# A change to a kernel

A Trainium2 kernel in raw Bass. Each change is traced through the code before it is run; then its result is given, and at the end why.

## The inputs

From the reference program:

~~~python
kernel_name = 'mk_recurrent_d2_jaxref_r8_63f2a5'
~~~

The reference program's inputs, by name, type and shape:

~~~text
L0_attn_x: float32 [2, 1024, 512]
L0_attn_Wq: float32 [512, 16, 32]
L0_attn_bq: float32 [16, 32]
L0_attn_Wk: float32 [512, 16, 8]
L0_attn_bk: float32 [16, 8]
L0_attn_Wv: float32 [512, 16, 8]
L0_attn_bv: float32 [16, 8]
L0_ffn_gate_w: float32 [513, 3]
L0_ffn_gate_b: float32 [3]
L0_ffn_w1: float32 [3, 512, 512]
L0_ffn_b1: float32 [3, 512]
L0_ffn_w2: float32 [3, 512, 512]
L0_ffn_b2: float32 [3, 512]
L1_attn_Wq: float32 [512, 512]
L1_attn_Wk: float32 [128, 512]
L1_attn_Wv: float32 [128, 512]
L1_attn_Wo: float32 [512, 512]
L1_ffn_qweight_gu: uint32 [64, 2752]
L1_ffn_qzeros_gu: uint32 [4, 344]
L1_ffn_scales_gu: float32 [4, 2752]
L1_ffn_g_idx_gu: int32 [512]
L1_ffn_qweight_down: uint32 [172, 512]
L1_ffn_qzeros_down: uint32 [10, 64]
L1_ffn_scales_down: float32 [10, 512]
L1_ffn_g_idx_down: int32 [1376]
~~~

## The kernel

This version passes the check below. Parts that the changes do not touch are left out, as marked.

~~~python
from contextlib import ExitStack
import concourse.bass as bass
from concourse import mybir
F32 = mybir.dt.float32
F32R = mybir.dt.float32r
U32 = mybir.dt.uint32
I32 = mybir.dt.int32
ALU = mybir.AluOpType
ACT = mybir.ActivationFunctionType
AX = mybir.AxisListType
P = 128
B, T, E = 2, 1024, 512
TOKENS = B * T
TILES = TOKENS // P
# ... lines 15 to 17 left out
KT = E // P
D, H, HKV = 16, 32, 8
G = H // HKV
EXPERTS = 3
EPS = 1e-5
QKV = 3 * D * HKV + EXPERTS + 1
NB = D * HKV
# ... lines 25 to 31 left out
def layer0(nc, x, Wq, bq, Wk, bk, Wv, bv, gate_w, gate_b, w1, b1, w2, b2, ident_d, strength_d, x1_d):
    with ExitStack() as ctx:
        def sb(name, shape, dt=F32):
            return ctx.enter_context(nc.sbuf_tensor(name, shape, dt))
        def sem(name):
            return ctx.enter_context(nc.semaphore(name))
        SL, UB, WB, AB = 2, 3, 3, 3
        NF = SL * KT
        BT = TILES // B
        QB = 3 * NB
        BR = 32 + EXPERTS
        w1h, w1l = sb("w1h", [P, SL, KT, E], F32R), sb("w1l", [P, SL, KT, E], F32R)
        w2h, w2l = sb("w2h", [P, SL, KT, E], F32R), sb("w2l", [P, SL, KT, E], F32R)
        wst = sb("wst", [P, WB, KT, E])
        w3h, w3l = sb("w3h", [P, KT, QKV], F32R), sb("w3l", [P, KT, QKV], F32R)
        b2r = sb("b2r", [BR, E], F32R)
        b2on = sb("b2on", [BR, B, SL, P], F32R)
        b1_sb, b1m = sb("b1_sb", [P, EXPERTS, KT]), sb("b1m", [P, B, SL, 2, KT])
        ident, ones = sb("ident", [P, P]), sb("ones", [P, P])
        mean_var, stats = sb("mean_var", [P, TILES, 2]), sb("stats", [P, TILES, 6])
        nmean, rstd, nmr = sb("nmean", [P, TILES]), sb("rstd", [P, TILES]), sb("nmr", [P, TILES])
        neg_half, veps = sb("neg_half", [P, TILES]), sb("veps", [P, TILES])
        abs_sum, strength, weighed = sb("abs_sum", [P, TILES]), sb("strength", [P, 2, TILES]), sb("weighed", [P, 2, TILES])
        bias_row = sb("bias_row", [P, B, QKV])
        lrow = sb("lrow", [1, B, 3 * EXPERTS])
        means, ratio = sb("means", [P, 2]), sb("ratio", [P, 1])
        logits0, ge, rank = sb("logits0", [P, EXPERTS]), sb("ge", [P, EXPERTS]), sb("rank", [P, EXPERTS])
        sel = sb("sel", [P, 2, EXPERTS])
        msk, oh = sb("msk", [P, B, SL, 2]), sb("oh", [P, B, SL, EXPERTS])
        idx = sb("idx", [1, B, SL], I32)
        prods, sel_slot = sb("prods", [P, 2, SL, EXPERTS]), sb("sel_slot", [P, B, 2, SL])
        em, emo, msel = sb("em", [BR, EXPERTS]), sb("emo", [BR, SL, EXPERTS]), sb("msel", [BR, SL])
        xb = sb("xb", [P, UB, TPC, E])
        xn = sb("xn", [P, 2, E])
        xth, xtl = sb("xth", [P, KT, CH], F32R), sb("xtl", [P, KT, CH], F32R)
        t0 = sb("t0", [P, 2, CH])
        ah, al = sb("ah", [P, AB, CH], F32R), sb("al", [P, AB, CH], F32R)
        qkv = sb("qkv", [P, TPC, QKV])
        moe = sb("moe", [P, TPC, E])
        pa, pb = sb("pa", [P, D, D, HKV]), sb("pb", [P, D, HKV, D])
        sc, at = sb("sc", [P, D, D]), sb("at", [P, D, D])
        so = sb("so", [P, D, HKV])
        s_sb = sb("s_sb", [P, TPC, D, HKV])
        gl, gexp = sb("gl", [P, TPC, EXPERTS]), sb("gexp", [P, TPC, EXPERTS])
        gt = sb("gt", [P, 6, TPC])
        coef, coef2 = sb("coef", [P, TPC, SL]), sb("coef2", [P, TPC, SL])
        bank = ctx.enter_context(nc.psum_tensor("bank", [P, 8, 512], F32))
        smax = bank[:, 1, 0:D]
        rsum = bank[:, 1, D:3 * D].rearrange("p (u d) -> p u d", u=2)
        b2f = t0[0:BR, 0]
        qst, w3f = wst[:, WB - 1], flat(wst[:, 1])[:, 0:KT * QKV].rearrange("p (k q) -> p k q", k=KT)
        pa_row = pa[:, :, :, :].rearrange("p a b c -> p (a b c)")
        gwr, junk = pa_row[0:1, 0:E * EXPERTS], pa_row[0:1, E * EXPERTS:(E + 1) * EXPERTS + E - EXPERTS]
# ... lines 85 to 96 stand in the diff
        weighed_done, ratio_ps, routed, masked = (sem(n) for n in ("weighed_done", "ratio_ps", "routed", "masked"))
        hi_done, w1_ready, w2_ready = sem("hi_done"), sem("w1_ready"), sem("w2_ready")
        xn_ready, tp_ready, xth_ready, xtl_ready = sem("xn_ready"), sem("tp_ready"), sem("xth_ready"), sem("xtl_ready")
        qkv_ps, qkv_ready = sem("qkv_ps"), sem("qkv_ready")
        p1_done, redA, sc_ready, exp_done, p2_done, redB = (sem(n) for n in ("p1_done", "redA", "sc_ready", "exp_done", "p2_done", "redB"))
        gl_ready, gexp_ready, coef_ready = sem("gl_ready"), sem("gexp_ready"), sem("coef_ready")
        f1_ps, act_ready, sum_ready, split_ready = (sem(n) for n in ("f1_ps", "act_ready", "sum_ready", "split_ready"))
        f2_step, moe_first, moe_ready = sem("f2_step"), sem("moe_first"), sem("moe_ready")
        gate_ready, x1_ready = sem("gate_ready"), sem("x1_ready")
        x1v = x1_d.rearrange("(c t p) e -> p c t e", p=P, t=TPC)
        xv = x.rearrange("b (c t p) e -> p (b c) t e", p=P, t=TPC)
        def piece(c):
            return (xb[:, 0], xb[:, 1], xb[:, 2], moe[:, :, :])[c]
        def piece_in(c):
            return (xin[0], xin[1], xin[2], x3_in)[c]
        def turn_bank(t):
            return bank[:, (0, 2, 0, 3)[t]]
        def project_bank(t):
            return bank[:, (0, 2, 3, 0)[t]]
        def router_bank(b):
            return bank[:, (5, 0)[b]]
        block = ctx.enter_context(nc.Block())
        @block.sync
        def _(sp):
            for c in range(2):
                sp.dma_start(xb[:, c], xv[:, c]).then_inc(xin[c], 16)
            sp.dma_start(qst, Wq.rearrange("(k p) d h -> p k (d h)", p=P)).then_inc(qkv_in, 16)
            sp.dma_start(w3f[:, :, NB:2 * NB], Wk.rearrange("(k p) d h -> p k (d h)", p=P)).then_inc(qkv_in, 16)
            sp.dma_start(w3f[:, :, 2 * NB:3 * NB], Wv.rearrange("(k p) d h -> p k (d h)", p=P)).then_inc(qkv_in, 16)
# ... lines 126 to 131 stand in the diff
            sp.wait_ge(routed, 1)
            first = [sp.value_load(idx[0:1, 0, s:s + 1], min_val=0, max_val=EXPERTS - 1) for s in range(SL)]
            weights(0, first[0])
            sp.wait_ge(w3_lo, 1)
            weights(1, first[0])
            weights(2, first[1])
            sp.wait_ge(w1_ready, 1)
            weights(3, first[1])
            sp.wait_ge(routed, 2)
            second = [sp.value_load(idx[0:1, 1, s:s + 1], min_val=0, max_val=EXPERTS - 1) for s in range(SL)]
            sp.wait_ge(w2_ready, 1)
            weights(4, second[0])
            sp.wait_ge(w1_ready, 2)
            weights(5, second[0])
            sp.wait_ge(w2_ready, 2)
            weights(6, second[1])
            for c in range(CHUNKS):
                u = c % UB
                sp.wait_ge(x1_ready, (c + 1) * TPC)
                sp.dma_start(x1v[:, c], xb[:, u]).then_inc(xout[u], 16)
                if c == 0:
                    sp.wait_ge(xout[0], 16)
                    sp.dma_start(xb[:, 0], xv[:, UB]).then_inc(xin[0], 16)
                    sp.wait_ge(w1_ready, 3)
                    weights(7, second[1])
            sp.wait_ge(xout[0], 32)
            sp.wait_ge(xout[1], 16)
            sp.wait_ge(xout[2], 16)
        @block.gpsimd
        def _(pool):
            pool.memset(ones[:, :], 1.0)
            pool.memset(neg_half[:, :], -0.5)
            pool.memset(w3f[:, :, QKV - 1:QKV], 0.0)
            pool.memset(bias_row[:, :, QKV - 1:QKV], 0.0)
            pool.memset(oh[:, :, :, :], 0.0)
            pool.drain().then_inc(consts, 1)
            def scales(c):
                tiles = slice(c * TPC, c * TPC + TPC)
                pool.wait_ge(mean_done, c + 1)
                pool.tensor_scalar(veps[:, tiles], mean_var[:, tiles, 1], EPS, None, ALU.add)
                pool.drain()
                pool.tensor_tensor(rstd[:, tiles], veps[:, tiles], neg_half[:, tiles], ALU.pow)
                pool.drain()
                pool.tensor_tensor(nmr[:, tiles], nmean[:, tiles], rstd[:, tiles], ALU.mult).then_inc(rstd_done, 1)
            def low_part_w2(n):
                pool.wait_ge(hi_done, n + 1)
                s = n % 4 // 2
                pool.tensor_tensor(w2l[:, s], wst[:, n % WB], w2h[:, s].bitcast(F32), ALU.subtract).then_inc(w2_ready, 1)
            def scores(c, t):
                i = c * TPC + t
                pool.wait_ge(qkv_ready, i + 1)
                if i > 0:
                    pool.wait_ge(redA, i)
                q = qkv[:, t, 0:NB].rearrange("p (d o h) -> p d o h", o=1, h=HKV).broadcast_to([P, D, D, HKV])
                k = qkv[:, t, NB:2 * NB].rearrange("p (o e h) -> p o e h", o=1, h=HKV).broadcast_to([P, D, D, HKV])
                pool.tensor_tensor(pa[:, :, :, :], q, k, ALU.mult).then_inc(p1_done, 1)
            def mix(c, t):
                i = c * TPC + t
                pool.wait_ge(exp_done, i + 1)
# ... lines 191 to 202 stand in the diff
            scores(0, 0)
            low_part_w2(1)
            scales(3)
            pool.wait_ge(abs_done, 3 * TPC)
            for c in range(CHUNKS):
                if c > 0:
                    scores(c, 0)
                for t in range(TPC):
                    if t + 1 < TPC:
                        scores(c, t + 1)
                    mix(c, t)
                    if t == 0 and c % 2 == 0:
                        low_part_w2(4 * (c // 2) + 3)
                if c == 1:
                    low_part_w2(5)
        @block.scalar
        def _(act):
            act.dma_start(ident[:, :], ident_d).then_inc(ident_in, 16)
            act.dma_start(gwr, gate_w[0:E].rearrange("(o a) e -> o (a e)", o=1)).then_inc(row_in, 16)
            act.dma_start(bqr, bq.rearrange("(o d) h -> o (d h)", o=1)).then_inc(row_in, 16)
            act.dma_start(brow[:, NB:2 * NB], bk.rearrange("(o d) h -> o (d h)", o=1)).then_inc(row_in, 16)
            act.dma_start(brow[:, 2 * NB:3 * NB], bv.rearrange("(o d) h -> o (d h)", o=1)).then_inc(row_in, 16)
# ... lines 225 to 231 stand in the diff
                act.wait_ge(piece_in(c), 16)
                act.wait_ge(mean_done, c + 1)
                for t in range(TPC):
                    k = c * TPC + t
                    if c < 2 and t % 2 == 0:
                        act.drain()
                    to = (bank[:, 6 + t % 2], bank[:, 6 + t % 2], magnitude[:, t], moe[:, t])[c]
                    act.activation(to, piece(c)[:, t], ACT.Abs, bias=nmean[:, k:k + 1],
                                   accum_out=abs_sum[:, k:k + 1]).then_inc(abs_done, 1)
            def first_token(b):
                k = b * BT
                act.wait_ge(rstd_done, 2 * b + 1)
                if b > 0:
                    act.wait_ge(lrow_ready, b)
                act.activation(x0n, piece(2 * b)[0:1, 0], ACT.Identity, bias=nmr[0:1, k:k + 1],
                               scale=rstd[0:1, k:k + 1]).then_inc(x0_ready, 1)
            def normalize(c, t):
                k = c * TPC + t
                if t == 0:
                    act.wait_ge(xin[c % UB], 16 * (c // UB + 1))
                    act.wait_ge(rstd_done, c + 1)
                if k >= 2:
                    act.wait_ge(tp_ready, k - 1)
                act.activation(xn[:, t % 2], xb[:, c % UB, t], ACT.Identity, bias=nmr[:, k:k + 1],
                               scale=rstd[:, k:k + 1]).then_inc(xn_ready, 1)
            def high_part_x(c, t):
                if c > 0 and t == 0:
                    act.wait_ge(f1_ps, c * NF)
                act.wait_ge(tp_ready, c * TPC + t + 1)
                act.activation(xth[:, :, t * P:t * P + P], turn_bank(t).rearrange("p (k q) -> p k q", k=KT),
                               ACT.Copy).then_inc(xth_ready, 1)
            def high_part_w(n):
                s = n % 4 // 2
                act.wait_ge(w_in[n % WB], 16 * (n // WB + 1))
                if n >= 4:
                    last = NF + s * KT + KT
                    act.wait_ge((f1_ps, f2_step)[n % 2], last)
                act.activation((w1h, w2h)[n % 2][:, s], wst[:, n % WB], ACT.Copy).then_inc(hi_done, 1)
            def functions(c, m):
                g, b, s, n = c * NF + m, c // 2, m // KT, m % KT
                act.wait_ge(f1_ps, g + 1)
                if g >= 2:
                    act.wait_ge(sum_ready, g - 1)
                for i, f in enumerate((ACT.Tanh, (ACT.Silu, ACT.Gelu)[s])):
                    to = (t0[:, m % 2], bank[:, 2 + m % 2])[i]
                    mm = act.activation(to, bank[:, 2 + m % 2], f, bias=b1m[:, b, s, i, n:n + 1], scale=msk[:, b, s, i:i + 1])
                mm.then_inc(act_ready, 1)
            def gate_silu(c, t):
                act.wait_ge(moe_ready, c * TPC + t + 1)
                if c + 1 < CHUNKS:
                    act.wait_ge(qkv_ready, (c + 2) * TPC)
                if t >= 1:
                    act.wait_ge(x1_ready, c * TPC + t)
                act.activation(bank[:, 0], moe[:, t], ACT.Silu).then_inc(gate_ready, 1)
            def exponentials(c, t):
                i = c * TPC + t
                act.wait_ge(sc_ready, i + 1)
                if i > 0:
                    act.wait_ge(p2_done, i)
                act.activation(at[:, :, :], sc[:, :, :], ACT.Exp, scale=D ** -0.5).then_inc(exp_done, 1)
            def first_slot(c):
                act.wait_ge(f2_step, c * NF + KT)
                act.wait_ge(coef_ready, c + 1)
                for t in range(TPC):
                    act.activation(moe[:, t], bank[:, 4 + t], ACT.Copy, scale=coef[:, t, 0:1]).then_inc(moe_first, 1)
            magnitudes(0)
            first_token(0)
            magnitudes(1)
            normalize(0, 0)
# ... lines 301 to 316 stand in the diff
            magnitudes(2)
            for c in range(CHUNKS):
                for m in range(NF):
                    if m == 0:
                        act.wait_ge(masked, 2 + c // 2)
                    functions(c, m)
                    if m == 5:
                        first_slot(c)
                    if c == 0 and m in (0, 1):
                        high_part_w(2 + m)
                    if c == 0 and m == 2:
                        magnitudes(3)
                    if c == 1 and m in (4, 6):
                        high_part_w(4 + (m - 4) // 2)
                    if c == 2 and m in (0, 1):
                        high_part_w(6 + m)
                    if c > 0 and m < TPC:
                        gate_silu(c - 1, m)
                    if m == 1:
                        act.wait_ge(gl_ready, c + 1)
                        act.activation(gexp[:, :, :], gl[:, :, :], ACT.Exp).then_inc(gexp_ready, 1)
                        exponentials(c, 0)
                    if m in (2, 4, 6):
                        exponentials(c, m // 2)
                    if c + 1 < CHUNKS and m in (5, 6):
                        normalize(c + 1, m - 5)
                if c + 1 < CHUNKS:
                    high_part_x(c + 1, 0)
                    normalize(c + 1, 2)
                    high_part_x(c + 1, 1)
                    normalize(c + 1, 3)
                    high_part_x(c + 1, 2)
                    high_part_x(c + 1, 3)
            for t in range(TPC):
                gate_silu(CHUNKS - 1, t)
        @block.vector
        def _(dve):
            def statistics(c):
                tiles = range(c * TPC, c * TPC + TPC)
                dve.wait_ge(piece_in(c), 16)
                for t in tiles:
                    dve.bn_stats(stats[:, t], piece(c)[:, t - c * TPC])
# ... lines 359 to 364 left out
            def low_part_x(c, t):
                dve.wait_ge(xth_ready, c * TPC + t + 1)
                dve.tensor_tensor(xtl[:, :, t * P:t * P + P], turn_bank(t).rearrange("p (k q) -> p k q", k=KT),
                                  xth[:, :, t * P:t * P + P].bitcast(F32), ALU.subtract).then_inc(xtl_ready, 1)
            def low_part_w1(n):
                dve.wait_ge(hi_done, n + 1)
                s = n % 4 // 2
                dve.tensor_tensor(w1l[:, s], wst[:, n % WB], w1h[:, s].bitcast(F32), ALU.subtract).then_inc(w1_ready, 1)
            def token_logits(b):
                gview = gwr.rearrange("p (a e) -> p e a", e=EXPERTS)
                dve.wait_ge(x0_ready, b + 1)
                for e in range(EXPERTS):
# ... lines 377 to 379 left out
            def weigh(b):
# ... lines 381 to 385 left out
                for k in range(2):
                    dve.tensor_tensor(weighed[:, k, tiles], strength[:, k, tiles], abs_sum[:, tiles], ALU.mult)
                dve.drain().then_inc(weighed_done, 1)
            def route(b):
# ... lines 390 to 392 left out
                dve.tensor_copy(logits0[:, :], at_bank[:, 2 * BT:2 * BT + EXPERTS])
                dve.tensor_copy(ge[:, :], at_bank[:, 2 * BT + 2 * EXPERTS:2 * BT + 3 * EXPERTS])
# ... lines 395 to 402 left out
                gates = bias_row[:, b, QB:QB + EXPERTS]
                dve.scalar_tensor_tensor(out=gates, in0=at_bank[:, 2 * BT + EXPERTS:2 * BT + 2 * EXPERTS],
# ... lines 405 to 412 left out
                dve.tensor_tensor(rank[:, 1:2], ge[:, 0:1], ge[:, 2:3], ALU.subtract)
# ... lines 414 to 424 left out
            def masks(b):
# ... lines 426 to 432 left out
                for s, e in enumerate((2, 1)):
                    dve.tensor_scalar(b1m[:, b, s, 0], b1_sb[:, 0], msk[:, b, s, 0:1], None, ALU.mult)
                    dve.tensor_scalar(b1m[:, b, s, 1], b1_sb[:, e], msk[:, b, s, 1:2], None, ALU.mult)
                dve.drain()
                for i in range(2):
                    dve.tensor_tensor(prods[:, i], oh[:, b], sel[:, i:i + 1].broadcast_to([P, SL, EXPERTS]), ALU.mult)
                dve.tensor_tensor(emo[:, :, :], oh[0:BR, b], em[:, :].rearrange("p (o e) -> p o e", o=1).broadcast_to([BR, SL, EXPERTS]),
# ... lines 440 to 444 left out
                for s in range(SL):
                    dve.tensor_scalar(b2on[:, b, s], ones[0:BR, :], msel[:, s:s + 1], None, ALU.mult)
                dve.drain().then_inc(masked, 1)
            def projected(c, t):
                i = c * TPC + t
                dve.wait_ge(qkv_ps, i + 1)
                dve.tensor_tensor(qkv[:, t], project_bank(t)[:, 0:QKV], bias_row[:, c // 2], ALU.add).then_inc(qkv_ready, 1)
            def scores(c, t):
# ... lines 453 to 457 left out
                dve.tensor_tensor(sc[:, :, :], sc[:, :, :], smax.rearrange("p (d o) -> p d o", o=1).broadcast_to([P, D, D]),
                                  ALU.subtract).then_inc(sc_ready, 1)
# ... lines 460 to 464 left out
            def mix(c, t):
# ... lines 466 to 468 left out
                dve.tensor_tensor(s_sb[:, t], so[:, :, :], rsum[:, t % 2].rearrange("p (d o) -> p d o", o=1).broadcast_to([P, D, HKV]),
                                  ALU.mult)
            def gate_shift(c):
                lg = qkv[:, :, QB:QB + EXPERTS]
                dve.tensor_reduce(gt[:, 0], lg, AX.X, ALU.max)
                dve.drain()
                dve.tensor_tensor(gl[:, :, :], lg, gt[:, 0].rearrange("p (t o) -> p t o", o=1).broadcast_to([P, TPC, EXPERTS]),
                                  ALU.subtract).then_inc(gl_ready, 1)
            def gate(c):
# ... lines 478 to 480 left out
                dve.tensor_tensor(gt[:, 1], gexp[:, :, 0], gexp[:, :, 1], ALU.max)
                dve.tensor_tensor(gt[:, 2], gexp[:, :, 0], gexp[:, :, 1], ALU.min)
                dve.drain()
                dve.tensor_tensor(gt[:, 3], gt[:, 1], gexp[:, :, 2], ALU.min)
                dve.tensor_tensor(gt[:, 4], gt[:, 1], gexp[:, :, 2], ALU.max)
                dve.drain()
                dve.tensor_tensor(gt[:, 5], gt[:, 3], gt[:, 2], ALU.max)
                dve.scalar_tensor_tensor(out=gt[:, 0], in0=gt[:, 0], scalar=1e-8, in1=gt[:, 4], op0=ALU.mult, op1=ALU.add)
                dve.drain()
                dve.tensor_tensor(gt[:, 0], gt[:, 0], gt[:, 5], ALU.add)
                dve.drain()
                dve.reciprocal(gt[:, 1], gt[:, 0])
                dve.drain()
                dve.tensor_tensor(gt[:, 4], gt[:, 4], gt[:, 1], ALU.mult)
                dve.tensor_tensor(gt[:, 5], gt[:, 5], gt[:, 1], ALU.mult)
                dve.drain()
                for i, dst in enumerate((coef, coef2)):
                    val = gt[:, 4 + i].rearrange("p (t o) -> p t o", o=1).broadcast_to([P, TPC, SL])
                    dve.tensor_tensor(dst[:, :, :], val, sel_slot[:, b, i:i + 1].broadcast_to([P, TPC, SL]), ALU.mult)
                dve.drain()
                dve.tensor_tensor(coef[:, :, :], coef[:, :, :], coef2[:, :, :], ALU.add).then_inc(coef_ready, 1)
            def sum_functions(c, m):
                dve.wait_ge(act_ready, c * NF + m + 1)
                dve.tensor_tensor(bank[:, 2 + m % 2], bank[:, 2 + m % 2], t0[:, m % 2], ALU.add).then_inc(sum_ready, 1)
            def low_part_a(c, m):
                g = c * NF + m
                if g >= AB:
                    dve.wait_ge(f2_step, g - AB + 1)
                dve.drain()
                dve.tensor_copy(ah[:, g % AB], bank[:, 2 + m % 2])
                dve.drain()
                dve.tensor_tensor(al[:, g % AB], bank[:, 2 + m % 2], ah[:, g % AB].bitcast(F32), ALU.subtract).then_inc(split_ready, 1)
            def second_slot(c):
                dve.wait_ge(moe_first, (c + 1) * TPC)
                dve.wait_ge(f2_step, (c + 1) * NF)
                for t in range(TPC):
                    dve.scalar_tensor_tensor(out=moe[:, t], in0=bank[:, 4 + t], scalar=coef[:, t, 1:2],
                                             in1=moe[:, t], op0=ALU.mult, op1=ALU.add).then_inc(moe_ready, 1)
            def finish(c, t):
                dve.wait_ge(gate_ready, c * TPC + t + 1)
                m4 = bank[:, 0].rearrange("p (a g) -> p a g", g=G)
                s4 = s_sb[:, t].rearrange("p d (h o) -> p (d h) o", o=1).broadcast_to([P, NB, G])
                dve.tensor_tensor(m4, m4, s4, ALU.mult)
# ... lines 524 to 530 stand in the diff
                dve.tensor_tensor(b2r[32:BR], b2f[32:BR], b2r[32:BR].bitcast(F32), ALU.subtract)
            dve.memset(b2f, 0.0)
            dve.drain().then_inc(masked, 1)
            statistics(0)
            statistics(1)
            dve.wait_ge(row_in, 16 * (4 + 2 * B))
            token_logits(0)
# ... lines 538 to 544 stand in the diff
            route(0)
            low_part_x(0, 2)
            low_part_x(0, 3)
            dve.tensor_reduce(brow[:, 0:NB], bqr.rearrange("p (d g) -> p d g", g=G), AX.X, ALU.add)
            dve.drain().then_inc(row_ready, 1)
            second_biases()
# ... lines 551 to 557 stand in the diff
            projected(0, 1)
            low_part_w1(0)
            token_logits(1)
            projected(0, 2)
            projected(0, 3)
            for c in range(CHUNKS):
                if c > 0:
                    for t in range(3):
                        projected(c, t)
                if c > 0:
                    scores(c, 0)
                    projected(c, 3)
                dve.drain()
                for m in range(NF):
                    sum_functions(c, m)
                    low_part_a(c, m)
                    if m == NF - 1 and c + 1 < CHUNKS:
                        low_part_x(c + 1, 0)
                        low_part_x(c + 1, 1)
                    if m == 0:
                        gate_shift(c)
                    if c > 0 and m < TPC:
                        finish(c - 1, m)
                    if m == 1:
                        sums(c, 0)
                    if m in (1, 3, 5):
                        scores(c, (m + 1) // 2)
                    if m in (2, 4, 6):
                        mix(c, m // 2 - 1)
                        sums(c, m // 2)
                    if m == 3:
                        gate(c)
                    if c == 0 and m == 0:
                        statistics(3)
                        scores(0, 0)
                    if c == 0 and m == 1:
                        low_part_w1(2)
                    if c == 0 and m == 4:
                        weigh(1)
                    if c == 0 and m == 6:
                        route(1)
                        masks(1)
# ... lines 600 to 611 left out
        def _(pe):
# ... lines 613 to 622 left out
            def project(c):
                for t in range(TPC):
# ... lines 625 to 629 left out
                    for k in range(KT):
                        mm = three(pe, project_bank(t)[:, 0:QKV], xth[:, k, t * P:t * P + P], xtl[:, k, t * P:t * P + P],
                                   w3h[:, k], w3l[:, k], k == 0, k == KT - 1)
                    mm.then_inc(qkv_ps, 1)
            def router(b):
                pe.wait_ge(lrow_ready, b + 1)
                pe.matmul(router_bank(b)[:, 2 * BT:2 * BT + 3 * EXPERTS], ones[0:1, :], lrow[0:1, b], start=True, stop=True).then_inc(lrow_ps, 1)
# ... lines 637 to 667 left out
            pe.wait_ge(ident_in, 16)
# ... lines 669 to 675 left out
            pe.matmul(bank[:, 4, 0:QB], ones[0:1, :], brow, start=True, stop=True).then_inc(row_ps, 1)
            pe.wait_ge(w3_lo, 1)
            project(0)
            pe.wait_ge(masked, 2)
# ... lines 680 to 705 left out
QKT = 2 * NB + E
NG = B * HKV
NBITS, PACK = 4, 8
def layer1_projections(nc, Wq, Wk, Wv, ident_d, rotate_d, cos_d, sin_d, x1_d, q_scr, k_scr, xth, xtl, v_all,
                       qz_gu, sc_gu, gi_gu, qz_d, sc_d, gi_d, shift_d, lane_shift_d, row_d, s_gu_scr, z_gu_scr, gi_scr,
                       hot_gu, hot_d, sd, zd, lane_shift, lent):
    with ExitStack() as ctx:
        def sb(name, shape, dt=F32):
            return ctx.enter_context(nc.sbuf_tensor("c_" + name, shape, dt))
        def sem(name):
            return ctx.enter_context(nc.semaphore("c_" + name))
# ... lines 717 to 737 left out
        bank = ctx.enter_context(nc.psum_tensor("c_bank", [P, 8, 512], F32))
        w_in, ident_in, table_in = sem("w_in"), sem("ident_in"), sem("table_in")
# ... lines 740 to 760 left out
        def _(sp):
# ... lines 762 to 772 left out
            sp.dma_start(idb, gi_scr.rearrange("(o k) -> o k", o=1).broadcast_to([2 * SD, E + INTER])).then_inc(idb_in, 16)
# ... lines 774 to 779 left out
            def store(c, u, b):
                for m in range(ROT):
                    sp.wait_ge(ql_ready, c * ROT + m + 1)
                    heads = P // D
                    if m < ROT - 1:
                        dst, parts = q_scr[bass.ds(b * (HKV * G) + m * heads, heads)], (qh, ql, qh)
                    else:
                        dst, parts = k_scr[bass.ds(b * HKV, HKV)], (qh, qh, ql)
# ... lines 788 to 803 left out
        def _(pool):
            pool.sem_inc(qc_ready, 2)
            pool.memset(v_all[:, :, :, D:], 0.0)
            pool.memset(neg_half[:, :], -0.5)
            pool.drain()
            pool.memset(v_all[:, :, :, D:D + 1], 1.0)
# ... lines 810 to 833 left out
        def _(act):
            act.dma_start(ident[:, :], ident_d).then_inc(ident_in, 16)
            act.dma_start(rotate[:, :], rotate_d).then_inc(ident_in, 16)
# ... lines 837 to 851 left out
            for o in range(OT):
                act.wait_ge(w_tp, o + 1)
                act.activation(wth[:, :, o * P:o * P + P], bank[:, o % 2].rearrange("p (k q) -> p k q", k=KT),
                               ACT.Copy).then_inc(w_hi, 1)
# ... lines 856 to 863 left out
            def high_parts(now, tiles):
                c = now[0]
                for t in tiles:
                    act.wait_ge(tp_ready, c * TPC + t + 2)
                    act.activation(xth[:, :, bass.ds((c * TPC + t) * P, P)], bank[:, t % 2].rearrange("p (k q) -> p k q", k=KT),
                                   ACT.Copy).then_inc(xth_ready, 1)
# ... lines 870 to 872 left out
            def body(now, after):
                c, u, b = now
                for m in range(OT):
# ... lines 876 to 881 left out
                    act.activation(qf[:, m % 2], bank[:, 2 + m % 2], ACT.Copy).then_inc(qf_ready, 1)
                    if m >= 1:
# ... lines 884 to 886 left out
                        act.activation(qh[:, k % 2], qs[:, k % 2], ACT.Copy).then_inc(qh_ready, 1)
# ... lines 888 to 893 left out
        def _(dve):
            dve.sem_inc(rope_ready, 2)
            dve.sem_inc(v_ready, 1)
            for o in range(OT):
                dve.wait_ge(w_hi, o + 1)
                dve.tensor_tensor(wtl[:, :, o * P:o * P + P], bank[:, o % 2].rearrange("p (k q) -> p k q", k=KT),
                                  wth[:, :, o * P:o * P + P].bitcast(F32), ALU.subtract).then_inc(w_lo, 1)
# ... lines 901 to 910 left out
            def small_arrays():
# ... lines 912 to 916 left out
                for packed, out, rows in ((zg, zu, ZR), (zdp, zdu, SD)):
                    n = packed.shape[1]
                    dve.tensor_tensor(out[:, :, :], packed[:, :].rearrange("p (c o) -> p c o", o=1).broadcast_to([rows, n, PACK]),
                                      shift[0:rows, :].rearrange("p (o i) -> p o i", o=1).broadcast_to([rows, n, PACK]),
                                      ALU.logical_shift_right)
                dve.drain()
                dve.tensor_tensor(sgl[:, :], sg[:, :], sgh[:, :].bitcast(F32), ALU.subtract)
                dve.tensor_tensor(sdl[:, :], sdn, sd[0:SD].bitcast(F32), ALU.subtract)
# ... lines 925 to 938 left out
            def low_parts(now, tiles):
                c = now[0]
                for t in tiles:
                    dve.wait_ge(xth_ready, c * TPC + t + 1)
                    at = bass.ds((c * TPC + t) * P, P)
                    dve.tensor_tensor(xtl[:, :, at], bank[:, t % 2].rearrange("p (k q) -> p k q", k=KT),
                                      xth[:, :, at].bitcast(F32), ALU.subtract).then_inc(xtl_ready, 1)
# ... lines 946 to 950 left out
            def body(now, after):
                c, u, b = now
                for m in range(ROT):
# ... lines 954 to 959 left out
                    dve.tensor_tensor(ql[:, m % 2], qs[:, m % 2], qh[:, m % 2].bitcast(F32), ALU.subtract).then_inc(ql_ready, 1)
# ... lines 961 to 965 left out
                for t in range(TPC):
                    last = dve.tensor_copy(v_all[:, bass.ds(b * HKV, HKV), u * TPC + t, 0:D],
                                           bank[:, 6, t * P:t * P + P].rearrange("p (g d) -> p g d", d=D))
# ... lines 969 to 974 left out
        def _(pe):
# ... lines 976 to 979 left out
            pe.wait_ge(ident_in, 32)
# ... lines 981 to 1021 left out
def layer1_ffn(nc, qw_gu, qw_d, hot_gu, hot_d, sd, zd, lane_shift, s_gu_scr, z_gu_scr, xth, xtl, acc):
    with ExitStack() as ctx:
        def sb(name, shape, dt=F32):
            return ctx.enter_context(nc.sbuf_tensor("d_" + name, shape, dt))
        def sem(name):
            return ctx.enter_context(nc.semaphore("d_" + name))
# ... lines 1028 to 1037 left out
        bank = ctx.enter_context(nc.psum_tensor("d_bank", [P, 8, 512], F32))
# ... lines 1039 to 1057 left out
        def _(sp):
            def body(s, b):
# ... lines 1060 to 1063 left out
                for n, kind in PIECES:
# ... lines 1065 to 1067 left out
                    if kind == "gu":
                        src = qgv[bass.ds((b * 2 + n) * (P // PACK), P // PACK), :, f0:f0 + w]
                        for h in range(2):
                            sp.dma_start(dst[:, h * W:h * W + w],
                                         src[:, h].rearrange("r (o f) -> r o f", o=1).broadcast_to([P // PACK, PACK, w])).then_inc(qw_in[n], 16)
                    else:
# ... lines 1074 to 1076 left out
                        sp.dma_start(dst[0:rows * PACK, :],
                                     src.rearrange("r (o f) -> r o f", o=1).broadcast_to([rows, PACK, E])).then_inc(qw_in2, 16)
# ... lines 1079 to 1094 left out
        def _(dve):
# ... lines 1096 to 1106 left out
            def piece(s, b, n, kind):
# ... lines 1108 to 1126 left out
                dve.tensor_tensor(v3(wf[:, :]), v3(wq[:, :]), v3(bank[:, first + 1]), ALU.subtract)
# ... lines 1128 to 1132 left out
                dve.tensor_tensor(into[1], v3(wf[:, :]), into[0].bitcast(F32), ALU.subtract).then_inc(w_ready, 1)
            def product(s, b, u, n):
# ... lines 1135 to 1138 left out
                dve.tensor_tensor(hl[0:rows, v], hs[0:rows, v], hh[0:rows, v].bitcast(F32), ALU.subtract).then_inc(hl_ready, 1)
# ... lines 1140 to 1173 left out
        def _(act):
            def body(s, b):
                if s == -1:
                    return
                for u in range(2):
                    for n in range(len(STEPS[s])):
# ... lines 1180 to 1188 left out
                        act.activation(hh[0:rows, v], hs[0:rows, v], ACT.Copy).then_inc(hh_ready, 1)
# ... lines 1190 to 1267 left out
QB = T // P
HALF = T // CH
QPH = CH // P
PART = 3 * D
# ... lines 1272 to 1276 left out
ITEMS = [(h, q, at, min(CH, (q + 1) * P - at)) for h in range(HG) for q in range(QB) for at in range(0, (q + 1) * P, CH)]
# ... lines 1278 to 1302 left out
def layer1_attention(nc, ident_d, mask_d, fixed_d, q_scr, k_scr, v_all, ctx_sb):
    with ExitStack() as ctx:
        def sb(name, shape, dt=F32):
            return ctx.enter_context(nc.sbuf_tensor("f_" + name, shape, dt))
        def sem(name):
            return ctx.enter_context(nc.semaphore("f_" + name))
# ... lines 1309 to 1312 left out
        vst = sb("vst", [P, STACKS, QB, 2 * D])
        prob = sb("prob", [P, 2, HG, CH])
        mx = sb("mx", [P, STACKS, 2, 2, QB])
        mx_first = sb("mx_first", [P, 2, 2, QB])
        mt = sb("mt", [HG * QB, STACKS, P], F32R)
        ctxt = sb("ctxt", [P, HALF, CH])
        rden = sb("rden", [P, QPH, HG])
        bank = ctx.enter_context(nc.psum_tensor("f_bank", [P, 8, 512], F32))
# ... lines 1321 to 1329 left out
        st_ps, exp_done, masked, av_done, vst_ready = (sem(n) for n in ("st_ps", "exp_done", "masked", "av_done", "vst_ready"))
# ... lines 1331 to 1364 left out
        def _(sp):
# ... lines 1366 to 1372 left out
            def maxima(g, first=False):
                n, u, _ = g
                sp.wait_ge(spare_free, (NI if first else use_of(n - 1, "turn maxima")) + 1 + SPARE)
                for par in range(2):
                    sp.dma_start(qst[M_ROW + par:M_ROW + par + 1, u].rearrange("o i (b q) -> o (i b) q", q=P).bitcast(F32),
                                 mt[par * 2 * QB:(par + 1) * 2 * QB, u].bitcast(F32)).then_inc(m_in[u], 16)
# ... lines 1379 to 1391 left out
        def _(pool):
# ... lines 1393 to 1396 left out
            def step(c, g, todo, before, after, second):
                n = g[0]
                h, k = UNITS[c // 2]
                if diagonal(h, k):
# ... lines 1401 to 1403 left out
                    pool.affine_select(out=p, in_=p, compare_op=ALU.is_ge, fill=0.0, base=0,
                                       pattern=[[0, 2], [1, P]], channel_multiplier=-1).then_inc(masked, 1)
# ... lines 1406 to 1411 left out
        def _(act):
# ... lines 1413 to 1416 left out
            def turn(n, h):
                act.wait_ge(av_done, n * NU + (QPH if h == 0 else NU) + 2)
                act.wait_ge(spare_ps, (use_of(n - 1, "turn half") if h == 0 else use_of(n, "turn the group before")) + 1)
                act.activation(ctxt[:, h], sum_bank, ACT.Copy).then_inc(ctxt_ready, 1)
            def step(c, g, todo, before, after, second):
# ... lines 1422 to 1430 left out
                act.activation(prob[:, c // 2 % 2, c % 2 * 2:c % 2 * 2 + 2, lo:], score_bank[c % 2][:, :, lo:], ACT.Exp,
                               scale=D ** -0.5).then_inc(exp_done, 1)
            groups(act, step, lambda g, number: turn(g[0], 1))
        @block.vector
        def _(dve):
            dve.wait_ge(fixed_in, 16)
            for u in range(STACKS):
                dve.tensor_copy(kst[:, u], fixed[:, :, :].broadcast_to([P, 2, T])).then_inc(cleared, 1)
# ... lines 1439 to 1456 left out
            def maxima(g, number, v):
                u = g[1]
                dve.wait_ge(spare_ps, number + 1)
                dve.tensor_copy(mt[:, u], spare[v][0:HG * QB, 0:P]).then_inc(spare_free, 1)
            def normalize(g, h, number, v):
# ... lines 1462 to 1464 left out
                turned = spare[v].rearrange("p (b h d) -> p b h d", h=HG, d=2 * D)
                dve.reciprocal(rden[:, :, :], turned[:, :, :, D])
                dve.drain()
                dve.tensor_tensor(ctx_sb[:, bass.ds(n, 1), h * QPH:(h + 1) * QPH].rearrange("p n b (h d) -> p (n b) h d", d=D),
                                  turned[:, :, :, 0:D], rden[:, :, :].rearrange("p b (h o) -> p b h o", o=1).broadcast_to([P, QPH, HG, D]),
# ... lines 1470 to 1489 left out
        def _(pe):
# ... lines 1491 to 1499 left out
            def maxima(g, number, v):
# ... lines 1501 to 1503 left out
                pe.transpose(spare[v][0:HG * QB, 0:P], mx[:, u].rearrange("p a b c -> p (a b c)"), ident[:, :]).then_inc(spare_ps, 1)
# ... lines 1505 to 1515 left out
            def weighed(g, i):
# ... lines 1517 to 1520 left out
                if diagonal(h, k):
                    pe.wait_ge(masked, n * DIAG + 2 * sum(diagonal(*unit) for unit in UNITS[:i + 1]))
# ... lines 1523 to 1527 left out
                for hh in range(HG):
                    mm = pe.matmul(sum_bank[2 * D * hh:2 * D * (hh + 1), lo:], vst[:, u, k], prob[:, i % 2, hh, lo:],
# ... lines 1530 to 1569 left out
def layer1_output(nc, Wo, ident_d, x1_d, ctx_sb, acc, out):
    with ExitStack() as ctx:
        def sb(name, shape, dt=F32):
            return ctx.enter_context(nc.sbuf_tensor("g_" + name, shape, dt))
        def sem(name):
            return ctx.enter_context(nc.semaphore("g_" + name))
# ... lines 1576 to 1582 left out
        bank = ctx.enter_context(nc.psum_tensor("g_bank", [P, 8, 512], F32))
# ... lines 1584 to 1618 left out
        def _(pool):
            pool.sem_inc(ct_tp, 2)
            with pool.Fori(0, B) as b:
                for qb in range(QB):
                    pool.wait_ge(ct_tp, b * QB + qb + 1)
                    pool.tensor_copy(ct[:, qb % 2].rearrange("p (g d) -> p g d", g=HKV),
                                     ctx_sb[:, bass.ds(b * HKV, HKV), qb]).then_inc(ct_ready, 1)
        @block.scalar
        def _(act):
            for o in range(KT):
                act.wait_ge(w_tp, o + 1)
                act.activation(woh[:, :, o * P:o * P + P], k4(bank[:, o % 2]), ACT.Copy).then_inc(w_hi, 1)
            def body(t, u, j):
                act.wait_ge(ct_tp, t + 3)
                act.wait_ge(proj_ps, t + 1)
                act.activation(cth[:, u], k4(bank[:, u]), ACT.Copy).then_inc(cth_ready, 1)
# ... lines 1635 to 1638 left out
        def _(dve):
            for o in range(KT):
                dve.wait_ge(w_hi, o + 1)
                dve.tensor_tensor(wol[:, :, o * P:o * P + P], k4(bank[:, o % 2]), woh[:, :, o * P:o * P + P].bitcast(F32),
                                  ALU.subtract).then_inc(w_lo, 1)
            dve.sem_inc(ctl_ready, 2)
            dve.wait_ge(x_in, 16)
            def low_part(t, u):
                dve.wait_ge(cth_ready, t + 1)
                dve.tensor_tensor(ctl[:, u], k4(bank[:, u]), cth[:, u].bitcast(F32), ALU.subtract).then_inc(ctl_ready, 1)
# ... lines 1649 to 1685 left out
def program(nc, i, out, x1=None):
    x1_d = nc.dram_tensor("x1_d", [TOKENS, E], F32).ap() if x1 is None else x1
    if x1 is None:
        layer0(nc, i["L0_attn_x"], i["L0_attn_Wq"], i["L0_attn_bq"], i["L0_attn_Wk"], i["L0_attn_bk"], i["L0_attn_Wv"],
               i["L0_attn_bv"], i["L0_ffn_gate_w"], i["L0_ffn_gate_b"], i["L0_ffn_w1"], i["L0_ffn_b1"], i["L0_ffn_w2"],
               i["L0_ffn_b2"], i["ident_d"], i["strength_d"], x1_d)
    q_scr = nc.dram_tensor("q_scr", [B * HKV * G, 3, D, T], F32).ap()
    k_scr = nc.dram_tensor("k_scr", [B * HKV, 3, D, T], F32).ap()
# ... lines 1694 to 1696 left out
    with nc.sbuf_tensor("acc", [P, TILES, E], F32) as acc, nc.sbuf_tensor("v_all", [P, NG, T // P, 2 * D], F32) as v_all:
# ... lines 1698 to 1711 left out
        with nc.sbuf_tensor("ctx_sb", [P, NG, T // P, HG * D], F32) as ctx_sb:
            layer1_attention(nc, i["ident_d"], i["mask_d"], i["fixed_d"], q_scr, k_scr, v_all, ctx_sb)
            layer1_output(nc, i["L1_attn_Wo"], i["ident_d"], x1_d, ctx_sb, acc, out)
def shape_constants():
    import numpy as np
    f = np.float32
    heads_per_tile = P // D
# ... lines 1719 to 1721 left out
    c["strength_d"] = np.stack([text / f((T - VISION) * E), ~text / f(VISION * E)], 1).astype(f)
    inv = (f(1.0) / (f(500000.0) ** (np.arange(0, D, 2, dtype=f) / f(D)))).astype(f)
# ... lines 1724 to 1733 left out
    for m in range(P):
        first = m % D < D // 2
        rotate[m + D // 2 if first else m - D // 2, m] = -1 if first else 1
# ... lines 1737 to 1758 left out
~~~

## The check

Each version is built for the chip and then run in the instruction-level simulator with its race detector on. The run must end, and the outputs must be finite and agree with the reference within bounds. A version can fail by a data race, a semaphore race, a deadlock, NaN or inf, wrong values, a read of memory that it has not written, or a refusal by the build. The simulator fills memory that was never written with NaN and refuses most reads of bytes that still belong to an earlier tile.

## Change 1, to the kernel above

~~~diff
--- before.py
+++ after.py
@@ -85,12 +85,13 @@
         magnitude = pb[:, :, :, :].rearrange("p a b c -> p (a b c)").rearrange("p (t e) -> p t e", t=TPC)
         qkv_row = flat(qkv[:, :, :])
         brow, bqr = qkv_row[0:1, 0:QB], qkv_row[0:1, QB:QB + E]
+        v_turned = w3f[:, :, 2 * NB:QB].rearrange("p k (d h) -> p k h d", h=HKV)
         x0n = s_sb[:, :, :, :].rearrange("p a b c -> p (a b c)")[0:1, :]
         xin = [sem(f"xin{u}") for u in range(UB)]
         x3_in = sem("x3_in")
         xout = [sem(f"xout{u}") for u in range(UB)]
         w_in = [sem(f"w_in{u}") for u in range(WB)]
-        qkv_in, ident_in, row_in, small_in = sem("qkv_in"), sem("ident_in"), sem("row_in"), sem("small_in")
+        qkv_in, ident_in, row_in, strength_in, small_in = (sem(n) for n in ("qkv_in", "ident_in", "row_in", "strength_in", "small_in"))
         consts, mean_done, rstd_done, abs_done = sem("consts"), sem("mean_done"), sem("rstd_done"), sem("abs_done")
         q_summed, w3_hi, w3_lo = sem("q_summed"), sem("w3_hi"), sem("w3_lo")
         row_ready, row_ps, x0_ready, lrow_ready, lrow_ps = (sem(n) for n in ("row_ready", "row_ps", "x0_ready", "lrow_ready", "lrow_ps"))
@@ -126,6 +127,10 @@
             sp.dma_start(w3f[:, :, QB:QB + EXPERTS], gate_w[0:E].rearrange("(k p) e -> p k e", p=P)).then_inc(qkv_in, 16)
             sp.dma_start(xb[:, 2], xv[:, 2]).then_inc(xin[2], 16)
             sp.dma_start(moe[:, :, :], xv[:, 3]).then_inc(x3_in, 16)
+            sp.dma_start(b1_sb[:, :, :], b1.rearrange("e (k p) -> p e k", p=P), allow_slow_non_contiguous=True).then_inc(small_in, 16)
+            sp.wait_ge(masked, 1)
+            sp.dma_start(b2f[0:EXPERTS], b2).then_inc(small_in, 16)
+            sp.dma_start(b2f[32:BR], b2).then_inc(small_in, 16)
             def weights(n, which):
                 w = (w1, w2)[n % 2]
                 sp.dma_start(wst[:, n % WB], w[bass.ds(which, 1)].rearrange("e (k p) f -> p (e k) f", p=P)).then_inc(w_in[n % WB], 16)
@@ -191,12 +196,16 @@
                 if i > 0:
                     pool.wait_ge(redB, i)
                 a = at[:, :, :].rearrange("p d (o e) -> p d o e", o=1).broadcast_to([P, D, HKV, D])
-                v = qkv[:, t, 2 * NB:3 * NB].rearrange("p (o e h) -> p o h e", o=1, h=HKV).broadcast_to([P, D, HKV, D])
+                v = qkv[:, t, 2 * NB:3 * NB].rearrange("p (o h e) -> p o h e", o=1, h=HKV).broadcast_to([P, D, HKV, D])
                 pool.tensor_tensor(pb[:, :, :, :], a, v, ALU.mult).then_inc(p2_done, 1)
             scales(0)
             scales(1)
             pool.wait_ge(w3_hi, 1)
-            pool.tensor_tensor(w3l[:, :, :], w3f, w3h[:, :, :].bitcast(F32), ALU.subtract).then_inc(w3_lo, 1)
+            pool.tensor_tensor(w3l[:, :, 0:2 * NB], w3f[:, :, 0:2 * NB], w3h[:, :, 0:2 * NB].bitcast(F32), ALU.subtract)
+            pool.tensor_tensor(w3l[:, :, 2 * NB:QB].rearrange("p k (h d) -> p k h d", h=HKV), v_turned,
+                               w3h[:, :, 2 * NB:QB].bitcast(F32).rearrange("p k (h d) -> p k h d", h=HKV), ALU.subtract)
+            pool.tensor_tensor(w3l[:, :, QB:], w3f[:, :, QB:], w3h[:, :, QB:].bitcast(F32), ALU.subtract)
+            pool.drain().then_inc(w3_lo, 1)
             scales(2)
             pool.wait_ge(lrow_ready, B)
             pool.wait_ge(w1_ready, 1)
@@ -225,7 +234,7 @@
             for b in range(B):
                 act.dma_start(lrow[:, b, EXPERTS:2 * EXPERTS], gate_w[E:E + 1]).then_inc(row_in, 16)
                 act.dma_start(lrow[:, b, 2 * EXPERTS:], gate_b.rearrange("(o e) -> o e", o=1)).then_inc(row_in, 16)
-            act.dma_start(strength[:, :, :], strength_d).then_inc(small_in, 16)
+            act.dma_start(strength[:, :, :], strength_d).then_inc(strength_in, 16)
             act.wait_ge(consts, 1)
             act.activation(weighed[:, 0, 0:1], neg_half[:, 0:1], ACT.Abs)
             def magnitudes(c):
@@ -301,16 +310,15 @@
             normalize(0, 1)
             high_part_x(0, 0)
             act.wait_ge(q_summed, 1)
-            act.activation(w3h[:, :, :], w3f, ACT.Copy).then_inc(w3_hi, 1)
+            act.activation(w3h[:, :, 0:2 * NB], w3f[:, :, 0:2 * NB], ACT.Copy)
+            act.activation(w3h[:, :, 2 * NB:QB].rearrange("p k (h d) -> p k h d", h=HKV), v_turned, ACT.Copy)
+            act.activation(w3h[:, :, QB:], w3f[:, :, QB:], ACT.Copy)
+            act.drain().then_inc(w3_hi, 1)
             normalize(0, 2)
             high_part_x(0, 1)
             normalize(0, 3)
             high_part_x(0, 2)
             high_part_x(0, 3)
-            act.dma_start(b1_sb[:, :, :], b1.rearrange("e (k p) -> p e k", p=P), allow_slow_non_contiguous=True).then_inc(small_in, 16)
-            act.wait_ge(masked, 1)
-            act.dma_start(b2f[0:EXPERTS], b2).then_inc(small_in, 16)
-            act.dma_start(b2f[32:BR], b2).then_inc(small_in, 16)
             first_token(1)
             high_part_w(0)
             high_part_w(1)
@@ -524,7 +532,7 @@
                 dve.drain()
                 dve.tensor_tensor(xb[:, c % UB, t], bank[:, 0], xb[:, c % UB, t], ALU.add).then_inc(x1_ready, 1)
             def second_biases():
-                dve.wait_ge(small_in, 64)
+                dve.wait_ge(small_in, 48)
                 dve.tensor_tensor(em[:, :], ident[0:BR, 0:EXPERTS], ident[0:BR, 32:BR], ALU.add)
                 dve.tensor_copy(b2r[:, :], b2f)
                 dve.drain()
@@ -538,7 +546,7 @@
             dve.wait_ge(consts, 1)
             dve.wait_ge(qkv_in, 64)
             dve.tensor_reduce(w3f[:, :, 0:NB], qst.rearrange("p k (d g) -> p k d g", g=G), AX.X, ALU.add).then_inc(q_summed, 1)
-            dve.wait_ge(small_in, 16)
+            dve.wait_ge(strength_in, 16)
             weigh(0)
             low_part_x(0, 0)
             low_part_x(0, 1)
@@ -551,7 +559,9 @@
             masks(0)
             dve.wait_ge(row_ps, 1)
             for b in range(B):
-                dve.tensor_copy(bias_row[:, b, 0:QB], bank[:, 4, 0:QB])
+                dve.tensor_copy(bias_row[:, b, 0:2 * NB], bank[:, 4, 0:2 * NB])
+                dve.tensor_copy(bias_row[:, b, 2 * NB:QB].rearrange("p (h d) -> p h d", h=HKV),
+                                bank[:, 4, 2 * NB:QB].rearrange("p (d h) -> p h d", h=HKV))
             dve.drain()
             statistics(2)
             projected(0, 0)
~~~

### Trace

1. Hunks in order:
 - `v_turned` is a view of the V columns of `w3f` (inside `wst[:, 1]`); `strength_in` is a new semaphore.
 - SP gains the loads of `b1_sb` and `b2f` (part of `t0`), with `wait_ge(masked, 1)`.
 - Pool `mix` reads V as `(o h e)`.
 - Pool's `w3l` subtraction becomes three pieces plus a drain carrying `w3_lo`.
 - The `strength` DMA increments `strength_in`.
 - ACT's `w3h` copy becomes three pieces plus a drain carrying `w3_hi`; ACT loses three DMAs and `wait_ge(masked, 1)`.
 - `second_biases` waits for `small_in` 48 instead of 64.
 - DVE waits for `strength_in` 16 before `weigh(0)`.
 - `bias_row` is filled by two copies per b, the second turned, from bank 4.

2. Column arithmetic. NB = 16*8 = 128, QB = 384, QKV = 384+3+1 = 388. The pieces 0:256, 256:384 and 384:388 cover every column of `w3h` and `w3l` once. `w3f` takes 4*388 = 1552 of the 2048 elements in `wst[:, 1]`. Nothing is left unwritten, and the names `NB`, `QB` and `w3f` are bound before `v_turned` uses them.

3. Does the permutation agree in weight, bias and reader? `v_turned` is `"p k (d h) -> p k h d"` with h = 8, so element (h, d) reads column 256+8d+h. It is written at 256+16h+d. For h=0,d=0 that is 256 to 256; h=1,d=0 reads 257 and lands at 272; h=7,d=15 is 383 to 383. Both `w3h` and `w3l` use that same map, so the low part subtracts the matching high element. Bias: `bank[:, 4, 2 * NB:QB].rearrange("p (d h) -> p h d", h=HKV)` reads 256+8d+h and lands at 256+16h+d. `projected` adds the bias column by column, so the two sides match. `mix` reads `(o h e)` with o=1, h=8, hence e=16, at 256+16h+e, with shape [P, 16, 8, 16] as before. `so` keeps its d, h order, since `pb` does. Gate columns 384:387 are not moved. Values agree.

4. Are the operands legal? The turned ACT copy has shape [P, 4, 8, 16], three free dims; partitions come from dim 0, and strides 388, 1, 8 stay within the row. The Trainium skill's SBUF page describes operands in a 4-D tensor layout. The Pool subtraction has the same three free dims as `pa` and `pb` on that engine. All its operands are in SBUF, so Pool's lack of PSUM access does not matter. The DVE copy reads PSUM fp32 with a stride and writes SBUF, one PSUM input. Output dtype F32R for `w3h` and `w3l` is unchanged.

5. Are the split halves ordered to their readers? ACT waits `q_summed` 1, which DVE raises after `wait_ge(qkv_in, 64)` and `consts` 1. So Wk, Wv, the gate columns and Pool's memset of column 387 have landed before any of the three copies. The three copies write disjoint columns; `act.drain().then_inc(w3_hi, 1)` follows all three. The skill's PSUM page names an increment on a drain as a standalone barrier, since drain waits for idle. Pool waits `w3_hi` 1, runs three disjoint subtractions, drains, and raises `w3_lo` once. `w3_lo` still totals 1; SP's `wait_ge(w3_lo, 1)` before `weights(1, ...)` therefore protects `w3f`, and the one before `weights(2, ...)` still stands over `qst`. PE waits `w3_lo` before `project(0)`, which implies `w3_hi`. Closed by the two drains.

6. Can SP stall at the new wait? DVE's first printed instructions are `dve.memset(b2f, 0.0)` and `dve.drain().then_inc(masked, 1)`, with no wait ahead. SP has already issued the x and QKV loads by then. So `masked` 1 arrives unconditionally, before SP needs `routed` 1. There is no cycle. The later values, 2 from `masks(0)` and 3 from `masks(1)`, all come from DVE.

7. Do the moved loads collide with users of `t0` or `b1_sb`? `b1_sb` is a separate tensor first loaded by this DMA. The `b2f` loads cover partitions 0:3 and 32:35, after the zeroing memset; the rest of the 35 rows stays zero. ACT's first write of `t0` is `functions(0, 0)`, behind `wait_ge(masked, 2)`. That value follows `masks(0)`, which follows `second_biases` on DVE, whose end is drained by masks. The removed ACT wait for 1 is thus subsumed.

8. Counts. `small_in` now gets 16 from b1 and 32 from b2, so 48 is the full sum, not an intermediate value. The skill's DMA page warns that DMAs in flight on a shared semaphore can fill each other's count; here only the full count is awaited among printed lines. `strength_in` has one DMA, awaited at its full 16 before `weigh(0)`; `weigh(1)` is later on the same engine. Lines 381-385 and 426-432 are left out, and the verdict does not rest on them.

9. Does `second_biases` lose an order on `ident`? The old `small_in` 64 included DMAs issued by ACT after its transposed reads. Now SP issues them early. DVE still ran `low_part_x(0, 0)` through `(0, 3)` first, each waiting `xth_ready`; ACT raises that after `tp_ready`, and PE waits `ident_in` 16 before its work. So `ident` has landed on that chain.

10. Bias copies. `wait_ge(row_ps, 1)` precedes both, and `dve.drain()` follows the loop before `projected(0, 0)`. Each writes disjoint columns of `bias_row`, and neither touches column 387 (Pool's memset) or the gate columns 384:387 that `route` writes. Bank 4 is read by DVE only after PE's matmul signalled; the expert sums that use bank 4 later need `split_ready` from DVE, further down its queue.

11. Weighing: permutation, totals and orders all close. The riskiest new access is SP's early DMA into `b2f`, closed by SP's `wait_ge(masked, 1)` and DVE's `wait_ge(small_in, 48)`. The riskiest data change, the turned V, is consistent in its four places. The forecast is a pass; the remaining doubt is a builder rule on the four-dim operands or an unseen line.

Verdict before the run: it passes the check (chance of passing: 90 in 100).

### Result

The version passed the check. It also gave the right result on a Trainium2 chip.

## Why change 1 passed

A near version failed with a semaphore race:

~~~text
SemaphoreRace: DVE (I-739) waits for semaphore $113 small_in >= 16, which can be met by SP (I-60) (incremented it to 16) and also by SP (I-63) (incremented it to 64): on hardware the wait may pass after either.
~~~

From that version to this one:

~~~diff
--- before.py
+++ after.py
@@ -92,5 +92,5 @@
         xout = [sem(f"xout{u}") for u in range(UB)]
         w_in = [sem(f"w_in{u}") for u in range(WB)]
-        qkv_in, ident_in, row_in, small_in = sem("qkv_in"), sem("ident_in"), sem("row_in"), sem("small_in")
+        qkv_in, ident_in, row_in, strength_in, small_in = (sem(n) for n in ("qkv_in", "ident_in", "row_in", "strength_in", "small_in"))
         consts, mean_done, rstd_done, abs_done = sem("consts"), sem("mean_done"), sem("rstd_done"), sem("abs_done")
         q_summed, w3_hi, w3_lo = sem("q_summed"), sem("w3_hi"), sem("w3_lo")
@@ -235,5 +235,5 @@
                 act.dma_start(lrow[:, b, EXPERTS:2 * EXPERTS], gate_w[E:E + 1]).then_inc(row_in, 16)
                 act.dma_start(lrow[:, b, 2 * EXPERTS:], gate_b.rearrange("(o e) -> o e", o=1)).then_inc(row_in, 16)
-            act.dma_start(strength[:, :, :], strength_d).then_inc(small_in, 16)
+            act.dma_start(strength[:, :, :], strength_d).then_inc(strength_in, 16)
             act.wait_ge(consts, 1)
             act.activation(weighed[:, 0, 0:1], neg_half[:, 0:1], ACT.Abs)
@@ -533,5 +533,5 @@
                 dve.tensor_tensor(xb[:, c % UB, t], bank[:, 0], xb[:, c % UB, t], ALU.add).then_inc(x1_ready, 1)
             def second_biases():
-                dve.wait_ge(small_in, 64)
+                dve.wait_ge(small_in, 48)
                 dve.tensor_tensor(em[:, :], ident[0:BR, 0:EXPERTS], ident[0:BR, 32:BR], ALU.add)
                 dve.tensor_copy(b2r[:, :], b2f)
@@ -547,5 +547,5 @@
             dve.wait_ge(qkv_in, 64)
             dve.tensor_reduce(w3f[:, :, 0:NB], qst.rearrange("p k (d g) -> p k d g", g=G), AX.X, ALU.add).then_inc(q_summed, 1)
-            dve.wait_ge(small_in, 16)
+            dve.wait_ge(strength_in, 16)
             weigh(0)
             low_part_x(0, 0)
~~~

The easiest place to break was moving the three bias loads from ACT to SP. There they are issued early, unordered with the `strength` load on ACT. The near version kept all four on `small_in`, and DVE waited for 16 of 64 before `weigh(0)`. The message says SP (I-60) could meet that wait at 16, and SP (I-63) at 64. `weigh` could therefore start without `strength` having landed.

Here `act.dma_start(strength[:, :, :], strength_d).then_inc(strength_in, 16)` has its own semaphore, which `dve.wait_ge(strength_in, 16)` awaits in full. The three SP loads make 48, and `dve.wait_ge(small_in, 48)` takes all of it. The rule comes from the message, and the Trainium skill's DMA page agrees: transfers in flight that share a semaphore can fill each other's count.

In the original kernel the wait for 16 was safe because ACT issued the other loads after `high_part_x(0, 3)`. DVE's wait stands before `low_part_x(0, 0)`. Likely PE could refill bank 0 for tile 2 only after that low part; those PE lines are left out.

The turned V also holds. Weight, low part and bias all place (h, d) at 256+16h+d, and `mix` reads it as `(o h e)`. The near version on a chip: not run.

The trace in hindsight. The forecast was right. Step 8 decided it: 16+32 = 48 on `small_in`, one load on `strength_in`, each awaited in full.

Step 5 is false in "the one before `weights(2, ...)` still stands over `qst`": a single `sp.wait_ge(w3_lo, 1)` precedes `weights(1, first[0])`, and `weights(2, first[1])` follows with no second wait. The cover for `qst` is still real through that wait.

Step 9 on `tp_ready` and step 10 on the expert sums in bank 4 rest partly on left-out PE lines. The result settles step 11's doubt about the four-dim operands: they built, and the version also ran right on a chip.

To carry over. When a DMA moves to another issuing engine, list every load on its semaphore and check each wait for less than their sum: an order that the old queue position gave may be gone.
